# A change to a kernel

A Trainium2 kernel in raw Bass. Each change is traced through the code before it is run; then its result is given, and at the end why.

## The inputs

From the reference program:

~~~python
kernel_name = 'mk_perceiver_d4_seqx_r2_40ef1f'
~~~

The reference program's inputs, by name, type and shape:

~~~text
x: float32 [8, 64, 512]
ctx_1024: float32 [8, 512, 512]
mask_BxSxS2_ff0: float32 [8, 64, 512]
L0_xattn_Wq: float32 [512, 512]
L0_xattn_bq: float32 [512]
L0_xattn_Wk: float32 [512, 512]
L0_xattn_bk: float32 [512]
L0_xattn_Wv: float32 [512, 512]
L0_xattn_bv: float32 [512]
L0_xattn_Wo: float32 [512, 512]
L0_xattn_bo: float32 [512]
L0_attn_w_qkv: float32 [1536, 512]
L0_attn_w_proj: float32 [512, 512]
L0_ffn_ln_scale: float32 [512]
L0_ffn_ln_bias: float32 [512]
L0_ffn_gate_w: float32 [8, 512]
L0_ffn_Wg: float32 [8, 512, 1024]
L0_ffn_Wu: float32 [8, 512, 1024]
L0_ffn_Wd: float32 [8, 1024, 512]
L0_ffn_sWg: float32 [512, 1024]
L0_ffn_sWu: float32 [512, 1024]
L0_ffn_sWd: float32 [1024, 512]
L1_xattn_Wq: float32 [512, 512]
L1_xattn_Wk: float32 [512, 512]
L1_xattn_Wv: float32 [512, 512]
L1_xattn_Wo: float32 [512, 512]
L1_xattn_pre_g: float32 [512]
L1_xattn_pre_b: float32 [512]
L1_xattn_ln_g: float32 [512]
L1_xattn_ln_b: float32 [512]
L1_attn_in_proj_W: float32 [4096, 512]
L1_attn_in_proj_b: float32 [4096]
L1_attn_conv_w: float32 [1024, 4]
L1_attn_conv_b: float32 [1024]
L1_attn_dyn_W: float32 [96, 1024]
L1_attn_dyn_b: float32 [96]
L1_attn_dt_c: float32 [32]
L1_attn_selB_W: float32 [64, 1024]
L1_attn_selC_W: float32 [64, 1024]
L1_attn_seldt_W: float32 [32, 1024]
L1_attn_beta_W: float32 [32, 1024]
L1_attn_beta_b: float32 [32]
L1_attn_rg_W: float32 [32, 1024]
L1_attn_rg_b: float32 [32]
L1_attn_ug_W: float32 [32, 1024]
L1_attn_ug_b: float32 [32]
L1_attn_Q_W: float32 [2048, 1024]
L1_attn_out_W: float32 [512, 1024]
L1_attn_D: float32 [1024]
L1_attn_rms_w: float32 [512]
L1_attn_gn_w: float32 [1024]
L1_attn_gn_b: float32 [1024]
L1_ffn_gate_W: float32 [512, 4]
L1_ffn_gate_b: float32 [4]
L1_ffn_W1: float32 [4, 512, 512]
L1_ffn_b1: float32 [4, 512]
L1_ffn_g1: float32 [4, 512]
L1_ffn_be1: float32 [4, 512]
L1_ffn_W2: float32 [4, 512, 512]
L1_ffn_b2: float32 [4, 512]
L1_ffn_g2: float32 [4, 512]
L1_ffn_be2: float32 [4, 512]
L2_xattn_Wq: float32 [512, 512]
L2_xattn_bq: float32 [512]
L2_xattn_Wk: float32 [512, 512]
L2_xattn_bk: float32 [512]
L2_xattn_Wv: float32 [512, 512]
L2_xattn_bv: float32 [512]
L2_attn_ln1_g: float32 [2, 512]
L2_attn_ln1_b: float32 [2, 512]
L2_attn_wq: float32 [2, 512, 512]
L2_attn_bq: float32 [2, 512]
L2_attn_wk: float32 [2, 512, 512]
L2_attn_bk: float32 [2, 512]
L2_attn_wv: float32 [2, 512, 512]
L2_attn_bv: float32 [2, 512]
L2_attn_wo: float32 [2, 512, 512]
L2_attn_bo: float32 [2, 512]
L2_attn_ln2_g: float32 [2, 512]
L2_attn_ln2_b: float32 [2, 512]
L2_attn_w1: float32 [2, 512, 2048]
L2_attn_b1: float32 [2, 2048]
L2_attn_w2: float32 [2, 2048, 512]
L2_attn_b2: float32 [2, 512]
L2_attn_lnf_g: float32 [512]
L2_attn_lnf_b: float32 [512]
L2_ffn_Wg: float32 [512, 8]
L2_ffn_W1: float32 [8, 512, 2048]
L2_ffn_W2: float32 [8, 2048, 512]
L3_xattn_Wq: float32 [512, 512]
L3_xattn_bq: float32 [512]
L3_xattn_Wk: float32 [512, 512]
L3_xattn_bk: float32 [512]
L3_xattn_Wv: float32 [512, 512]
L3_xattn_bv: float32 [512]
L3_xattn_Wo: float32 [512, 512]
L3_xattn_bo: float32 [512]
L3_attn_Wq: float32 [512, 512]
L3_attn_bq: float32 [512]
L3_attn_Wk: float32 [512, 512]
L3_attn_bk: float32 [512]
L3_attn_Wv: float32 [512, 512]
L3_attn_bv: float32 [512]
L3_attn_Wo: float32 [512, 512]
L3_attn_bo: float32 [512]
L3_attn_W1: float32 [512, 2048]
L3_attn_b1: float32 [2048]
L3_attn_W2: float32 [2048, 512]
L3_attn_b2: float32 [512]
L3_attn_g1: float32 [512]
L3_attn_beta1: float32 [512]
L3_attn_g2: float32 [512]
L3_attn_beta2: float32 [512]
L3_ffn_gate_w: float32 [32, 512]
L3_ffn_gate_b: float32 [32]
L3_ffn_w1: float32 [32, 513, 2048]
L3_ffn_w2: float32 [32, 2049, 512]
~~~

## The kernel

This version passes the check below. Parts that the changes do not touch are left out, as marked.

~~~python
from contextlib import ExitStack, contextmanager
import numpy as np
import concourse.bass as bass
from concourse import mybir
F32 = mybir.dt.float32
ACT = mybir.ActivationFunctionType
ALU = mybir.AluOpType
X = mybir.AxisListType.X
P = 128
B, S, D = 8, 64, 512
N = B * S
T = N // P
C = D // P
# ... lines 14 to 19 left out
        self.sem, self.made, self.base = sem, 0, 0
    def up(self, n=1):
        self.made += n * Signal.times
        return self.sem, n
    def at(self, n):
        return self.sem, self.base + n
# ... lines 26 to 49 left out
        self.yT = self.sb("normed_features", [P, C, N])
        self.ident = self.sb("identity", [P, P])
        self.ones = self.sb("ones_rows", [P, P])
# ... lines 53 to 59 left out
        self.ps = ctx.enter_context(nc.psum_tensor("banks", [P, 8, 512], F32))
# ... lines 61 to 63 left out
    def local(self, **shapes):
        with ExitStack() as s:
            self.count += 1
            yield [s.enter_context(self.nc.sbuf_tensor(f"{n}_{self.count}", sh, F32)) for n, sh in shapes.items()]
# ... lines 68 to 95 left out
    made, x_landed, filled = m.sig("constants_made"), m.sig("x_landed"), m.fresh("slots_filled")
# ... lines 97 to 115 left out
        for dst, src in pairs:
# ... lines 117 to 122 left out
def normalise(m, dst, src, eps, rms=False, dstT=None, scale=None, bias=None, ahead=None, vectors=None):
    summed, ready, rooted = m.sig("moments_step"), m.sig("variance_ready"), m.sig("rstd_ready")
    normed, turned = m.sig("tile_normed"), m.sig("turned")
# ... lines 126 to 191 left out
    product, taken_a, taken_v = m.sig("features_product"), m.sig("features_taken_act"), m.sig("features_taken_dve")
# ... lines 193 to 240 left out
def linear_tokens(m, dst, srcT, w, buf, kchunks, brow=None, add=None, sent=None, ahead=None):
    landed, product = m.sig("weights_landed_0"), m.sig("tokens_product")
    with m.block() as block:
        there = (sent.sem, sent.made) if sent else landed.at(16)
        @block.sync
        def _(sp):
            if not sent:
                sp.dma_start(buf[:], w).then_inc(*landed.up(16))
            start_loads(sp, ahead)
        @block.tensor
        def _(pe):
            pe.wait_ge(*there)
            for t in range(T):
                for k in range(kchunks):
                    ins = pe.matmul(m.ps[:, t, :], srcT[:, k, t * P:(t + 1) * P], buf[:, k, :],
                                    start=(k == 0), stop=(k == kchunks - 1))
                ins.then_inc(*product.up())
        @block.vector
        def _(dve):
            step = Chain(dve, m.sig("tokens_step"))
            if brow is not None and add is not None:
                dve.wait_ge(*there)
                for t in range(T):
                    ins = dve.tensor_tensor(dst[:, t, :], add[:, t, :], brow[:, t, :] if brow is m.y else brow, ALU.add)
                step(ins)
            for t in range(T):
                dve.wait_ge(*product.at(t + 1))
                if add is not None:
                    dve.tensor_tensor(dst[:, t, :], m.ps[:, t, :], (add if brow is None else dst)[:, t, :], ALU.add)
                elif brow is not None:
                    dve.tensor_tensor(dst[:, t, :], m.ps[:, t, :], brow, ALU.add)
                else:
                    dve.tensor_copy(dst[:, t, :], m.ps[:, t, :])
# ... lines 274 to 281 left out
def cross_attention(m, oT, qT, hd, scale, wkb, wvb, ctxT, kbias=None, vbias=None, mask=None, clip=None, knorm=None,
                    ahead=None):
    J = D // hd // 2
    G = P // hd
    R = 4
# ... lines 287 to 293 left out
    projected, k_taken, v_taken, q_spread = s("kv_projected"), s("k_taken"), s("v_taken"), s("q_spread")
    scored, max_ready, exp_done, inverted, scaled = s("scored"), s("max_ready"), s("probs_exp"), s("sum_inverted"), s("probs_scaled")
    turned, turned_taken, attended, o_taken = s("probs_turned"), s("probs_turned_taken"), s("attended"), s("attended_taken")
# ... lines 297 to 301 left out
    with m.local(kT=[P, 2, C, SK], v=[P, 2, KC, D], qs=[P, 2, C, S],
# ... lines 303 to 306 left out
        ps = m.ps
# ... lines 308 to 385 left out
            def scores(par, g):
                for r in range(G):
                    rows = slice(hd * r, hd * r + hd)
                    for half in range(2):
                        c = 2 * g + half
                        ins = pe.matmul(ps[S * half:S * half + S, 2 + r, :], qs[rows, par, c, :], kT[rows, par, c, :],
                                        start=True, stop=True)
                ins.then_inc(*scored.up())
# ... lines 394 to 405 left out
            def attend(b, par, g):
                pe.wait_ge(*turned_taken.at(TBN + J * b + G * g + G))
                if g == 0:
                    pe.wait_ge(*v_taken.at(KC * b + KC))
                    pe.wait_ge(*o_taken.at(b + 1))
                for half in range(2):
                    c = 2 * g + half
                    for k in range(KC):
                        for r in range(G):
                            rows = slice(hd * r, hd * r + hd)
                            ins = pe.matmul(ps[rows, 6, c * S:(c + 1) * S], v[:, par, k, c * P + hd * r:c * P + hd * r + hd],
                                            prT[:, G * g + r, k, S * half:S * half + S],
                                            start=(k == 0), stop=(k == KC - 1))
                ins.then_inc(*attended.up())
# ... lines 420 to 447 left out
            def spread(b, par, first=False):
                if not first:
                    act.wait_ge(*scored.at(2 * b - 1))
                act.activation(qs[:, par, :, :], qT[:].rearrange("p c (b n) -> p b c n", b=B)[:, b, :, :], ACT.Copy)\
                   .then_inc(*q_spread.up())
# ... lines 453 to 462 left out
            def power(b, par, j):
                act.wait_ge(*max_ready.at(J * b + j + 1))
                src = sc[:, j % 2, :] if pre else ps[:, 2 + j % G, :]
                act.activation(pr[:, j % R, :], src, ACT.Exp, bias=col[:, par, j, 1:2],
                               scale=1.0 if mask is not None else scale,
                               accum_out=col[:, par, j, 2:3]).then_inc(*exp_done.up())
# ... lines 469 to 505 left out
        def _(dve):
# ... lines 507 to 521 left out
            def row_max(b, par, j, step, first=False):
                dve.wait_ge(*scored.at(2 * b + j // G + 1))
                src = ps[:, 2 + j % G, :]
# ... lines 525 to 531 left out
                if pre:
                    src = sc[:, j % 2, :]
# ... lines 534 to 536 left out
            def invert(b, par, j):
                dve.wait_ge(*exp_done.at(J * b + j + 1))
                dve.reciprocal(col[:, par, j, 3:4], col[:, par, j, 2:3]).then_inc(*inverted.up())
            def take_v(b, par, r):
                dve.wait_ge(*projected.at(UN * b + C + r + 1))
                if vbias is None:
                    dve.tensor_copy(v[:, par, r, :], ps[:, r % 2, :]).then_inc(*v_taken.up())
                else:
                    dve.tensor_tensor(v[:, par, r, :], ps[:, r % 2, :], vbias, ALU.add).then_inc(*v_taken.up())
# ... lines 546 to 557 left out
            def body(b, par, last, step):
                end = last and par == 1
                for j in range(J):
                    dve.wait_ge(*turned.at(J * b + j + 1))
                    dve.tensor_copy(prT[:, j % RP, :, :], ps[:, TB[j % 2], :].rearrange("p (k n) -> p k n", k=KC))\
                       .then_inc(*turned_taken.up())
# ... lines 564 to 569 left out
                    if not end:
                        for u in range(U * j, U * j + U):
                            if u >= C:
                                take_v(b + 1, 1 - par, u - C)
                    if j + 2 < J:
                        invert(b, par, j + 2)
                    elif not end:
                        invert(b + 1, 1 - par, j + 2 - J)
                dve.wait_ge(*attended.at(2 * b + 2))
                ins = dve.tensor_copy(oT[:].rearrange("p c (b n) -> p b c n", b=B)[:, b, :, :],
# ... lines 580 to 725 stand in the diff
    with m.local(qT=[P, C, N], oT=[P, C, N], w=[P, C, D], bv=[P, D], bo=[P, D], b=[P, 2, C],
                 wkb=[P, C, D], wvb=[P, C, D], ctxT=[P, 2, C, SK]) as (qT, oT, w, bv, bo, b, wkb, wvb, ctxT):
        normalise(m, m.y, m.x, 1e-5, dstT=m.yT, ahead=(
            vectors, (w[:], d["L0_xattn_Wq"]), (b[:, 0, :], d["L0_xattn_bq"]), (b[:, 1, :], d["L0_xattn_bk"]),
            (bv[:], d["L0_xattn_bv"].partition_broadcast(P)), (bo[:], d["L0_xattn_bo"].partition_broadcast(P))))
        linear_features(m, [(qT, None, w, m.yT, b[:, 0, :], ACT.Identity)], sent=vectors,
                        ahead=first_loads(m, wkb, wvb, ctxT, d["L0_xattn_Wk"], d["L0_xattn_Wv"]))
        cross_attention(m, oT, qT, 32, 32 ** -0.5, wkb, wvb, ctxT, b[:, 1, :], bv[:],
                        mask=d["mask"], ahead=(out_sent, (w[:], d["L0_xattn_Wo"])))
        linear_tokens(m, m.x, oT, None, w, C, bo[:], m.x, sent=out_sent)
# ... lines 736 to 750 stand in the diff
    with m.local(qT=[P, C, N], oT=[P, C, N], w=[P, C, D], bv=[P, D], bo=[P, D], b=[P, 2, C],
                 wkb=[P, C, D], wvb=[P, C, D], ctxT=[P, 2, C, SK]) as (qT, oT, w, bv, bo, b, wkb, wvb, ctxT):
        normalise(m, m.y, m.x, 1e-5, dstT=m.yT, ahead=(
            vectors, (w[:], d["L3_xattn_Wq"]), (b[:, 0, :], d["L3_xattn_bq"]), (b[:, 1, :], d["L3_xattn_bk"]),
            (bv[:], d["L3_xattn_bv"].partition_broadcast(P)), (bo[:], d["L3_xattn_bo"].partition_broadcast(P))))
        linear_features(m, [(qT, None, w, m.yT, b[:, 0, :], ACT.Identity)], sent=vectors,
                        ahead=first_loads(m, wkb, wvb, ctxT, d["L3_xattn_Wk"], d["L3_xattn_Wv"]))
        cross_attention(m, oT, qT, 32, 32 ** -0.5, wkb, wvb, ctxT, b[:, 1, :], bv[:],
                        ahead=(out_sent, (w[:], d["L3_xattn_Wo"])))
        linear_tokens(m, m.x, oT, None, w, C, bo[:], m.x, sent=out_sent)
def gate_scores(m, weights, srcT, E, brow=None, sent=None, ahead=None):
    scored = m.sig("gate_scored")
    with m.block() as block:
        send(block, ahead)
        @block.tensor
        def _(pe):
            pe.wait_ge(sent.sem, sent.made)
# ... lines 768 to 773 left out
            ins.then_inc(*scored.up())
def route(m, w, E, k, before, normal, eps=0.0, renormal=True):
    step_s, centred, powered = m.sig("route_step"), m.sig("route_centred"), m.sig("route_exp")
    with m.local(sc=[P, T, E], one=[P, T], cmp=[P, T, E, E], eq=[P, T, E, E], sel=[P, T, E]) as \
            (sc, one, cmp, eq, sel), m.block() as block:
        @block.scalar
        def _(act):
            act.wait_ge(*centred.at(1))
            act.activation(sc[:], sc[:], ACT.Exp).then_inc(*powered.up())
        @block.vector
        def _(dve):
            step = Chain(dve, step_s)
            wide = lambda a: a.unsqueeze(2).to_broadcast([P, T, E])
            step(dve.tensor_copy(sc[:], m.ps[:, 0, 0:T * E].rearrange("p (t e) -> p t e", t=T)))
            step(dve.tensor_reduce(one[:], sc[:], X, ALU.max))
            dve.tensor_tensor(sc[:], sc[:], wide(one[:]), ALU.subtract).then_inc(*centred.up())
            dve.wait_ge(*powered.at(1))
# ... lines 791 to 809 left out
def L0_ffn(m):
    d, E, F = m.d, 8, 1024
    FC = F // P
    H, HALF = 64, 512
# ... lines 814 to 817 left out
    R = 8
    s = m.sig
    vectors = s("gate_vectors")
    landed = [s(f"unit_landed{r}") for r in range(R)]
    made, centred, powered, step_s = s("sort_constants"), s("route_centred"), s("route_exp"), s("route_step")
    var_ready, rooted, scored = s("gate_var"), s("gate_rstd"), s("gate_scored")
# ... lines 824 to 829 left out
    turned, act_took, dve_took = s("slot_h_turned"), s("slot_hT_act"), s("slot_hT_dve")
    down_done, o_taken, back = s("slot_down"), s("slot_o_taken"), [m.fresh(f"rows_back{t}") for t in range(T)]
# ... lines 832 to 853 left out
    with m.local(ring=[P, R, C * F], gw=[P, C, E], gws=[P, 2, C, E], ln=[P, 2, C], before=[P, E, E], place=[P, E]) as \
            (ring, gw, gws, ln, before, place):
        def rows_of(u, k):
            return ring[:, u % R, :].rearrange("p (k f) -> p k f", k=k)
        def pairs_of(u):
            name, slot = units[u]
            if name == "up":
                part = ring[:, u % R, :].rearrange("p (two k f) -> p two k f", two=2, k=C)
                cols = slice(HALF * slot, HALF * slot + HALF)
# ... lines 863 to 874 left out
        with m.local(hs=[P, FC, N], xt=[P, 2, D], xT=[P, 2, C, P], sg=[P, 2, HALF], h=[P, F], hT=[P, FC, P], o=[P, 2, D],
                     w=[P, T, E], sc=[P, T, E], sel=[P, T, E], pos=[P, T, E], tmp=[P, T, E], one=[P, T],
                     cmp=[P, T, E, E], eq=[P, T, E, E], tri=[P, P], full=[P, P], nb=[P, 5, E], least=[P, 2, T],
                     share=[P, 2, T], marks=[1, 2 * E], idf=[1, 2 * E]) as \
# ... lines 879 to 1190 left out
    vectors, out_sent = m.sig("vectors_and_Wq"), m.sig("Wo_sent")
    with m.local(qT=[P, C, N], oT=[P, C, N], w=[P, C, D], pre=[P, 2, C], ln=[P, 2, C], rows=[P, 2, D],
                 wkb=[P, C, D], wvb=[P, C, D], ctxT=[P, 2, C, SK]) as (qT, oT, w, pre, ln, rows, wkb, wvb, ctxT):
# ... lines 1194 to 1205 left out
        product, gelu_done, step_s = m.sig("tokens_product"), m.sig("gelu_done"), m.sig("gelu_step")
# ... lines 1207 to 1230 left out
    turned = m.sig("turned")
# ... lines 1232 to 1246 left out
    vectors, first_sent = s("gate_vectors"), s("first_expert_sent")
    w1_landed, w2_landed = s("e1_landed"), s("e2_landed")
    first, second, var_ready, rooted = s("e_first"), s("e_second"), s("e_var"), s("e_rstd")
    hidden, normed, turned, relued, step_s = s("e_hidden_normed"), s("e_normed"), s("e_turned"), s("e_relu"), s("e_step")
    with m.local(w=[P, T, E], gw=[P, C, E], gb=[1, E], before=[P, E, E], w1=[P, C, D], w2=[P, C, D], h=[P, T, D],
                 o=[P, T, D], hT=[P, C, N], b1=[P, E, D], b2=[P, E, D], g1=[P, E, C], be1=[P, E, C], g2=[P, E, D],
                 be2=[P, E, D]) as (w, gw, gb, before, w1, w2, h, o, hT, b1, b2, g1, be1, g2, be2):
# ... lines 1254 to 1360 left out
def L2_xattn(m):
    d = m.d
    scale = (D / 16) ** 0.5
    s = m.sig
    ctxt_landed, ctx_landed = [s("pair_ctxT_landed0"), s("pair_ctxT_landed1")], [s("pair_ctx_landed0"), s("pair_ctx_landed1")]
    scored, max_ready, powered, scaled = s("pair_scored"), s("pair_max_ready"), s("pair_exp"), s("pair_scaled")
    turned, taken, attended, o_taken, step_s = s("pair_turned"), s("pair_turned_taken"), s("pair_attended"), s("pair_attended_taken"), s("pair_step")
    biased, o_turned = s("pair_bias_scored"), s("pair_output_turned")
    with m.local(qT=[P, C, N], q2T=[P, C, N], w=[P, C, D], w2=[P, C, D], b=[P, 2, C], bv=[P, D],
# ... lines 1370 to 1373 left out
        vectors, k_sent = s("vectors_and_Wq"), s("Wk_sent")
# ... lines 1375 to 1381 left out
        with m.local(pr=[P, 2, SK], prT=[P, 2, KC, P], o=[P, 2, D],
# ... lines 1383 to 1393 left out
            def _(pe):
# ... lines 1395 to 1399 left out
                def scores(t):
                    pe.wait_ge(*ctxt_landed[t % 2].at(16 * (t // 2)))
                    if t >= 2:
                        pe.wait_ge(*powered.at(t - 1))
                    for c in range(C):
                        for half in range(2):
                            ins = pe.matmul(ps[64 * half:64 * half + 64, t % 2, :],
                                            q2T[:, c, t * P + 64 * half:t * P + 64 * half + 64],
                                            ctxT[:, t % 2, half, c, :], start=(c == 0), stop=(c == C - 1))
                    ins.then_inc(*scored.up())
                def turn_probs(t):
                    pe.wait_ge(*powered.at(t + 1))
                    if t >= 2:
                        pe.wait_ge(*taken.at(t - 1))
                    for k in range(KC):
                        ins = pe.transpose(ps[:, 2 + t % 2, k * P:(k + 1) * P], pr[:, t % 2, k * P:(k + 1) * P],
                                           m.ident[:])
                    ins.then_inc(*turned.up())
                def attend(t):
                    pe.wait_ge(*ctx_landed[t % 2].at(16 * (t // 2)))
                    pe.wait_ge(*taken.at(t + 1))
                    if t >= 2:
                        pe.wait_ge(*scaled.at(t - 1))
                    for k in range(KC):
                        for half in range(2):
                            ins = pe.matmul(ps[64 * half:64 * half + 64, 4 + t % 2, :],
                                            prT[:, t % 2, k, 64 * half:64 * half + 64], ctx[:, t % 2, half, k, :],
                                            start=(k == 0), stop=(k == KC - 1))
                    ins.then_inc(*attended.up())
                def turn_output(t):
                    pe.wait_ge(*scaled.at(t + 1))
                    if t >= 1:
                        pe.wait_ge(*o_taken.at(t))
                    for c in range(C):
                        ins = pe.transpose(ps[:, 6, c * P:(c + 1) * P], o[:, t % 2, c * P:(c + 1) * P], m.ident[:])
                    ins.then_inc(*o_turned.up())
# ... lines 1436 to 1446 left out
            def _(act):
                def power(t):
                    act.wait_ge(*max_ready.at(t + 1))
                    if t >= 2:
                        act.wait_ge(*turned.at(t - 1))
                    act.activation(pr[:, t % 2, :], ps[:, t % 2, :], ACT.Exp, bias=col[:, t, 2:3], scale=scale,
                                   accum_out=col[:, t, 3:4]).then_inc(*powered.up())
                def take_output(t):
                    act.wait_ge(*o_turned.at(t + 1))
                    act.activation(m.yT[:, :, t * P:(t + 1) * P], ps[:, 6, :].rearrange("p (c n) -> p c n", c=C),
                                   ACT.Copy).then_inc(*o_taken.up())
# ... lines 1458 to 1466 left out
            def _(dve):
                step = Chain(dve, step_s)
                def row_max(t):
                    dve.wait_ge(*scored.at(t + 1))
# ... lines 1471 to 1474 left out
                def take_probs(t):
                    dve.wait_ge(*turned.at(t + 1))
                    dve.tensor_copy(prT[:, t % 2, :, :], ps[:, 2 + t % 2, :].rearrange("p (k n) -> p k n", k=KC))\
                       .then_inc(*taken.up())
                def scale_output(t):
                    step(dve.reciprocal(col[:, t, 4:5], col[:, t, 3:4]))
                    dve.wait_ge(*attended.at(t + 1))
                    if t >= 2:
                        dve.wait_ge(*o_turned.at(t - 1))
# ... lines 1484 to 1489 left out
                for t in range(T):
                    take_probs(t)
                    if t + 2 < T:
                        row_max(t + 2)
                    scale_output(t)
        linear_tokens(m, m.x, m.yT, None, w, C, bv[:], m.x, sent=vectors)
def transformer_layer(m, z, n, ln1, wq, bq, wk, bk, wv, bv, wo, bo, ln2, w1, b1, w2, b2, act, allowed=None, rope=None):
    d = m.d
    FF = 2048
    q_sent, v_sent, out_sent, ffn_sent = m.sig("Wq_sent"), m.sig("Wv_sent"), m.sig("Wo_sent"), m.sig("ffn_weights_sent")
# ... lines 1500 to 1508 stand in the diff
                (wqo[:], d[wq]), (bvr[:], d[bv].partition_broadcast(P)), (bor[:], d[bo].partition_broadcast(P)),
                *([(bound[:], d[allowed])] if allowed else []),
                *([(perm[:], d["rope_turn"]), (trig[:], d["rope_trig"])] if rope else [])))
# ... lines 1512 to 1526 stand in the diff
    turned, sin_s, cos_s = m.sig("pairs_turned"), m.sig("sin_multiplied"), m.sig("cos_multiplied")
    with m.local(tmp=[P, 2 * C, N]) as (tmp,), m.block() as block:
        over = lambda a: a.unsqueeze(1).to_broadcast([P, B, S])
        part = lambda n: (qT, kT)[n // C][:, n % C, :].rearrange("p (b s) -> p b s", b=B)
        by_batch = lambda a: a.rearrange("p (b s) -> p b s", b=B)
        @block.tensor
        def _(pe):
            for n in range(2 * C):
                pe.matmul(m.ps[:, n, :], perm[:], (qT, kT)[n // C][:, n % C, :], start=True, stop=True)\
                  .then_inc(*turned.up())
        @block.gpsimd
        def _(pool):
            for n in range(2 * C):
                pool.wait_ge(*turned.at(n + 1))
                pool.tensor_tensor(part(n), part(n), over(trig[:, 0, :]), ALU.mult).then_inc(*cos_s.up())
        @block.vector
        def _(dve):
            for n in range(2 * C):
                dve.wait_ge(*turned.at(n + 1))
# ... lines 1546 to 1551 left out
def L2_attn(m):
    normalise(m, m.y, m.x, 1e-5)
    with m.local(n=[P, T, D]) as (n,):
        for i in range(2):
            g = lambda a: f"L2_attn_{a}_{i}"
            transformer_layer(m, m.y, n, (g("ln1_g"), g("ln1_b")), g("wq"), g("bq"), g("wk"), g("bk"), g("wv"), g("bv"),
                              g("wo"), g("bo"), (g("ln2_g"), g("ln2_b")), g("w1"), g("b1"), g("w2"), g("b2"), ACT.Gelu,
                              allowed="strided")
        with m.local(rows=[P, 2, D]) as (rows,):
# ... lines 1561 to 1563 left out
            with m.block() as block:
                @block.vector
                def _(dve):
                    step = Chain(dve, scaled)
                    over = lambda a: a.unsqueeze(1).to_broadcast([P, T, D])
                    dve.wait_ge(rows_sent.sem, rows_sent.made)
# ... lines 1570 to 1575 left out
    with m.local(n=[P, T, D]) as (n,):
# ... lines 1577 to 1579 left out
def L2_ffn(m):
# ... lines 1581 to 1583 left out
    vectors = s("switch_vectors")
    w1_landed = [[s(f"switch_w1_landed{odd}{i}") for i in range(4)] for odd in range(2)]
    w2_landed = [s(f"switch_w2_landed{i}") for i in range(4)]
    with m.local(xT=[P, C, E + 1, SL], cmbT=[P, E, N], wa=[P, 2, 4, C, 512], wb=[P, 4, 4, D]) as (xT, cmbT, wa, wb):
        with m.local(w=[P, T, E], gw=[P, C, E], before=[P, E, E], earlier=[P, P], place=[P, CAP], one=[P, T, E],
# ... lines 1589 to 1597 left out
            chosen, counted, step_s, dispatched = s("chosen"), s("counted"), s("dispatch_step"), s("dispatched")
            gathered, gathered_taken, weighed, c_turned = s("gathered"), s("gathered_taken"), s("weighed"), s("combine_turned")
            zeroed, c_taken = s("dispatch_zeroed"), s("combine_turned_taken")
# ... lines 1601 to 1662 left out
        up_done, gelu_done, turned, mine_ready = s("switch_up"), s("switch_gelu"), s("switch_turned"), s("switch_mine_ready")
        taken = [s("switch_turned_taken_dve"), s("switch_turned_taken_act")]
        down_done, o_taken, combined, cleared = s("switch_down"), s("switch_o_taken"), s("switch_combined"), s("switch_cleared")
        HALF = 64
        with m.local(mine=[P, 2, C, SL], cm=[P, 2, N], hq=[P, 2, 512], hT=[P, 2, 512], o=[P, 2, D]) as \
# ... lines 1668 to 1764 left out
    vectors = s("last_vectors")
    with m.local(kept=[E, B, S], mT=[P, C, E + 1, B], oT=[P, C, B, E], b1c=[P, E, FC], b2c=[P, E, C],
                 wa=[P, 2, Q, F], wb=[P, 2, Q, Q, D], fold=[P, B], gw=[P, C, E], gb=[E, 1]) as \
# ... lines 1768 to 1775 left out
        scored, centred, powered, step_s = s("gate_scored"), s("route_centred"), s("route_exp"), s("route_step")
        kept_ready, k_turned, kt_taken, merged, merged_taken = s("kept_ready"), s("kept_turned"), s("kept_turned_taken"), s("merged"), s("merged_taken")
        with m.local(sc=[E, B, S], left=[E, B, S], top=[E, B, 8], one=[E, B], keptT=[P, T, E]) as \
# ... lines 1779 to 1842 left out
        biased, h_ready, parts_copied, summed, o_taken = s("last_biased"), s("last_h_ready"), s("last_parts_copied"), s("last_summed"), s("last_o_taken")
        mine_ready, zeroed = s("last_mine_ready"), s("last_zeroed")
        with m.local(hq=[P, 512], pre=[P, FC, B], h=[P, FC, B4], part=[P, D],
                     mine=[P, 2, C, B4]) as (hq, pre, h, part, mine):
# ... lines 1847 to 1924 left out
        o_turned, o_copied, given = s("experts_turned"), s("experts_turned_taken"), s("given_back")
        with m.local(o=[E, B, D]) as (o,), m.block() as block:
# ... lines 1927 to 1954 left out
    with m.local(pairs=[P, 6, NC, N], va=[P, NC, N], u=[P, NC, N], W=[P, NC, 512], vecs=[P, 8, NC], convw=[P, NC, 4],
                 inb=[P, 4 * NC], rmsw=[P, C]) as (pairs, va, u, W, vecs, convw, inb, rmsw):
# ... lines 1957 to 1959 left out
        out_sent = s("out_weights_sent")
        vectors, k_sent, small_sent = s("vectors_and_V"), s("K0_sent"), s("small_sent")
# ... lines 1962 to 1969 left out
        small = SmallParts(pairs, W)
# ... lines 1971 to 1977 left out
        with m.local(quantT=[P, 2, N], qw=[P, 2, NC, P], mean=[P, P]) as (quantT, qw, mean):
# ... lines 1979 to 1984 left out
        linear_tokens(m, m.x, va, None, W, NC, m.y, m.x, sent=out_sent)
def convolution(m, u, v, w, vecs):
    NC = 8
    done, step_s = m.sig("convolved"), m.sig("conv_step")
# ... lines 1989 to 2006 left out
class SmallParts:
    def __init__(self, pairs, W):
        H, NC = 32, 8
# ... lines 2010 to 2199 left out
def L1_scan(m, pairs, q, u, qw):
    NC = 8
    CB = NC * B
# ... lines 2203 to 2294 left out
def L1_gate_and_norm(m, y, u, z, squares, zw, mean, z_landed, vecs, inb, ahead):
    NC, CB = 8, 8 * B
# ... lines 2297 to 2381 left out
def _lay_out(inputs):
# ... lines 2383 to 2452 left out
    NC, H = 8, 32
# ... lines 2454 to 2461 left out
    L = "L1_attn_"
# ... lines 2463 to 2474 left out
    Q = np.stack([g["L1_attn_Q_W"][0::2], g["L1_attn_Q_W"][1::2]])
# ... lines 2476 to 2503 left out
~~~

## The check

Each version is built for the chip and then run in the instruction-level simulator with its race detector on. The run must end, and the outputs must be finite and agree with the reference within bounds. A version can fail by a data race, a semaphore race, a deadlock, NaN or inf, wrong values, a read of memory that it has not written, or a refusal by the build. The simulator fills memory that was never written with NaN and refuses most reads of bytes that still belong to an earlier tile.

## Change 1, to the kernel above

~~~diff
--- before.py
+++ after.py
@@ -580,146 +580,249 @@
                                       ps[:, 6, 0:C * S].rearrange("p (c n) -> p c n", c=C))
                 ins.then_inc(*o_taken.up())
             run(dve, body, 2 * ((2 if pre else 1) * J + (2 if knorm else 0)))
-def self_attention(m, oT, qT, kT, v, scale, clip=None, bound=None, custom=False, ahead=None):
-    H, hd, R = 16, 32, 4
+def attention(m, z, qT, kT, wv, wo, v_sent, out_sent, scale, vrow=None, orow=None, clip=None, bound=None, custom=False,
+              ahead=None):
+    H, hd, R, H2 = 16, 32, 4, 8
+    W = hd if custom else hd + 1
     s = m.sig
-    scored, scores_taken, step_s = s("self_scored"), s("self_scores_taken"), s("self_step")
-    centred, powered, inverted, zeroed = s("self_centred"), s("self_exp"), s("self_sum_inverted"), s("self_zeroed")
-    probs_ready = s("self_probs_ready")
-    turned, turned_taken = s("self_turned"), s("self_turned_taken")
-    attended, o_taken = s("self_attended"), s("self_attended_taken")
-    with m.local(sc=[P, 3, H, S], bd=[P, 2, H, P], prT=[P, 2, H, P], col=[P, 3, 3, H]) as (sc, bd, prT, col), \
+    scored, scores_taken, centred, powered = s("self_scored"), s("self_scores_taken"), s("self_centred"), s("self_exp")
+    v_done, v_taken, v_ready = s("self_values"), s("self_values_taken"), s("self_value_extras")
+    turned, turned_taken, attended, normed = s("self_turned"), s("self_turned_taken"), s("self_attended"), s("self_normed")
+    o_turned, o_taken, product, added, step_s = s("self_o_turned"), s("self_o_taken"), s("self_product"), s("self_added"), s("self_step")
+    with m.local(sc=[P, 2, H, S], prT=[P, 2, H2, P], v=[P, B, H2, W], o=[P, 2, D], oT=[P, 2, C, P], col=[P, T, 4, H],
+                 vbias=[P, H2, hd], edge=[P, S], mix=[P, D]) as (sc, prT, v, o, oT, col, vbias, edge, mix), \
             m.block() as block:
         ps = m.ps
         send(block, ahead)
+        parity = lambda a: a.rearrange("p (i q n) -> p q i n", q=2, n=hd)
         @block.gpsimd
         def _(pool):
-            pool.memset(bd[:], 0.0).then_inc(*zeroed.up())
+            if not custom:
+                pool.memset(v[:, :, :, hd:hd + 1], 1.0).then_inc(*v_ready.up())
+            if vrow is not None:
+                pool.wait_ge(v_sent.sem, v_sent.made)
+                for q in range(2):
+                    rows = slice(64 * q, 64 * q + 64)
+                    if q or not custom:
+                        pool.wait_ge(*v_ready.at(q + (0 if custom else 1)))
+                    pool.tensor_copy(vbias[rows], parity(vrow)[rows, q]).then_inc(*v_ready.up())
         @block.tensor
         def _(pe):
             def scores(t):
-                if t >= 1:
-                    pe.wait_ge(*scores_taken.at(2 * t))
-                for h in range(H):
-                    rows = slice(hd * (h % R), hd * (h % R) + hd)
-                    ins = pe.matmul(ps[:, h % R, (h // R) * P:(h // R) * P + P],
-                                    qT[rows, h // R, t * P:(t + 1) * P], kT[rows, h // R, t * P:(t + 1) * P],
-                                    start=True, stop=True)
+                if t:
+                    pe.wait_ge(*scores_taken.at(t))
+                for c in range(R):
+                    for side in range(2):
+                        cols = slice(t * P + S * side, t * P + S * side + S)
+                        for r in range(R):
+                            rows = slice(hd * r, hd * r + hd)
+                            ins = pe.matmul(ps[S * side:S * side + S, r, c * S:(c + 1) * S], qT[rows, c, cols], kT[rows, c, cols],
+                                            start=True, stop=True)
                 ins.then_inc(*scored.up())
-            def turn_probs(t):
-                pe.wait_ge(*probs_ready.at(t + 1))
-                for g in range(R):
-                    n = R * t + g
-                    if n >= 2:
-                        pe.wait_ge(*turned_taken.at(n - 1))
-                    for k in range(R):
-                        ins = pe.transpose(ps[:, 4 + g % 2, k * P:(k + 1) * P], bd[:, t % 2, R * g + k, :], m.ident[:])
-                    ins.then_inc(*turned.up())
+            def values(t):
+                for i in range(2):
+                    b = 2 * t + i
+                    for k in range(C):
+                        for q in range(2):
+                            ins = pe.matmul(ps[64 * q:64 * q + 64, 4 + t, 256 * i:256 * i + 256], m.yT[:, k, b * S:(b + 1) * S],
+                                            parity(wv[:, k, :])[:, q], start=(k == 0), stop=(k == C - 1))
+                ins.then_inc(*v_done.up())
+            def turn_probs(t, g):
+                if g == 0:
+                    pe.wait_ge(*powered.at(t + 1))
+                if t == 0 and g == 0:
+                    pe.wait_ge(*v_taken.at(1))
+                else:
+                    pe.wait_ge(*turned_taken.at(2 * t + g))
+                for i in range(R):
+                    pair = sc[:, t % 2, 8 * g + 2 * i:8 * g + 2 * i + 2, :].rearrange("p h n -> p (h n)")
+                    ins = pe.transpose(ps[:, 4, i * P:(i + 1) * P], pair, m.ident[:])
+                ins.then_inc(*turned.up())
             def attend(t):
-                pe.wait_ge(*turned_taken.at(R * t + R))
-                if t >= 1:
-                    pe.wait_ge(*o_taken.at(t))
-                for n in range(H):
-                    r, c = n // R, n % R
-                    h = R * c + r
-                    ins = pe.matmul(ps[hd * r:hd * r + hd, 6, c * P:(c + 1) * P], v[:, t, hd * h:hd * h + hd],
-                                    prT[:, t % 2, n, :], start=True, stop=True)
+                pe.wait_ge(*turned_taken.at(2 * t + 2))
+                if t:
+                    pe.wait_ge(*normed.at(t))
+                else:
+                    pe.wait_ge(*v_taken.at(T))
+                    if not custom:
+                        pe.wait_ge(*v_ready.at(1))
+                for i in range(H2):
+                    for side in range(2):
+                        for q in range(2):
+                            keys = slice(64 * q, 64 * q + 64)
+                            ins = pe.matmul(ps[S * side:S * side + S, 5 + q, W * i:W * i + W],
+                                            prT[keys, t % 2, i, S * side:S * side + S], v[keys, 2 * t + side, i, :],
+                                            start=True, stop=True)
+                if custom:
+                    for side in range(2):
+                        for q in range(2):
+                            keys = slice(64 * q, 64 * q + 64)
+                            ins = pe.matmul(ps[S * side:S * side + S, 5 + q, 256:512], m.ones[keys, 0:S],
+                                            v[keys, 2 * t + side, :, :].rearrange("p i n -> p (i n)"), start=True, stop=True)
                 ins.then_inc(*attended.up())
+            def turn_output(t):
+                pe.wait_ge(*normed.at(t + 1))
+                if t:
+                    pe.wait_ge(*added.at(t))
+                for c in range(C):
+                    ins = pe.transpose(ps[:, 7, c * P:(c + 1) * P], o[:, t % 2, c * P:(c + 1) * P], m.ident[:])
+                ins.then_inc(*o_turned.up())
+            def project(t):
+                pe.wait_ge(*o_taken.at(t + 1))
+                if t == 0:
+                    pe.wait_ge(out_sent.sem, out_sent.made)
+                for k in range(C):
+                    ins = pe.matmul(ps[:, 7, :], oT[:, t % 2, k, :], wo[:, k, :], start=(k == 0), stop=(k == C - 1))
+                ins.then_inc(*product.up())
             scores(0)
+            pe.wait_ge(v_sent.sem, v_sent.made)
+            values(0)
+            values(1)
             scores(1)
-            for t in range(T):
-                turn_probs(t)
-                if t + 2 < T:
-                    scores(t + 2)
-                    attend(t)
-            attend(T - 2)
-            attend(T - 1)
+            values(2)
+            turn_probs(0, 0)
+            values(3)
+            turn_probs(0, 1)
+            scores(2)
+            attend(0)
+            for t in range(T - 1):
+                turn_probs(t + 1, 0)
+                turn_output(t)
+                turn_probs(t + 1, 1)
+                project(t)
+                if t + 3 < T:
+                    scores(t + 3)
+                attend(t + 1)
+            turn_output(T - 1)
+            project(T - 1)
         @block.scalar
         def _(act):
-            def take_scores(t):
-                act.wait_ge(*scored.at(t + 1))
-                if t >= 3:
-                    act.wait_ge(*probs_ready.at(t - 2))
-                for half in range(2):
-                    rows = slice(64 * half, 64 * half + 64)
-                    src = ps[rows, 0:R, :].rearrange("p r (c n) -> p r c n", c=R)[:, :, :, 64 * half:64 * half + 64]
-                    act.activation(sc[rows, t % 3, :, :].rearrange("p (r c) n -> p r c n", r=R), src, ACT.Copy,
-                                   scale=scale).then_inc(*scores_taken.up())
             def power(t):
                 act.wait_ge(*centred.at(t + 1))
-                act.activation(sc[:, t % 3, :, :], sc[:, t % 3, :, :], ACT.Exp).then_inc(*powered.up())
-            def take_turned(t):
-                for g in range(R):
-                    act.wait_ge(*turned.at(R * t + g + 1))
-                    if g == 0 and t >= 2:
-                        act.wait_ge(*attended.at(t - 1))
-                    act.activation(prT[:, t % 2, R * g:R * g + R, :].rearrange("p g n -> p (g n)"), ps[:, 4 + g % 2, :],
-                                   ACT.Copy).then_inc(*turned_taken.up())
-            take_scores(0)
+                act.activation(sc[:, t % 2, :, :], sc[:, t % 2, :, :], ACT.Exp, scale=scale).then_inc(*powered.up())
+            def take_turned(t, g):
+                act.wait_ge(*turned.at(2 * t + g + 1))
+                if g == 0 and t >= 2:
+                    act.wait_ge(*attended.at(t - 1))
+                act.activation(prT[:, t % 2, R * g:R * g + R, :].rearrange("p g n -> p (g n)"), ps[:, 4, :], ACT.Copy)\
+                   .then_inc(*turned_taken.up())
+            def take_output(t):
+                act.wait_ge(*o_turned.at(t + 1))
+                if t >= 2:
+                    act.wait_ge(*product.at(t - 1))
+                act.activation(oT[:, t % 2, :, :].rearrange("p c n -> p (c n)"), ps[:, 7, :], ACT.Copy).then_inc(*o_taken.up())
             power(0)
-            for t in range(T):
-                if t + 1 < T:
-                    take_scores(t + 1)
-                take_turned(t)
-                if t + 1 < T:
-                    power(t + 1)
+            power(1)
+            take_turned(0, 0)
+            take_turned(0, 1)
+            power(2)
+            for t in range(T - 1):
+                take_turned(t + 1, 0)
+                take_output(t)
+                take_turned(t + 1, 1)
+                if t + 3 < T:
+                    power(t + 3)
+            take_output(T - 1)
         @block.vector
         def _(dve):
             step = Chain(dve, step_s)
-            def wide(a):
-                return a.unsqueeze(2).to_broadcast([P, H, S])
-            def rows_of(a):
-                return a.unsqueeze(1).to_broadcast([P, H, S])
+            heads = lambda a: a.rearrange("p (c r) n -> p r c n", r=R)
+            cells = lambda a: a.rearrange("p (c r) -> p r c", r=R)
             def centre(t):
-                w = sc[:, t % 3, :, :]
-                dve.wait_ge(*scores_taken.at(2 * t + 2))
-                if clip is not None:
-                    step(dve.scalar_tensor_tensor(w, w, -clip, rows_of(bound), ALU.max, ALU.min))
-                elif bound is not None:
-                    step(dve.tensor_tensor(w, w, rows_of(bound), ALU.min))
-                step(dve.tensor_reduce(col[:, t % 3, 0, :], w, X, ALU.max))
-                dve.tensor_tensor(w, w, wide(col[:, t % 3, 0, :]), ALU.subtract).then_inc(*centred.up())
-            def finish(t):
-                w = sc[:, t % 3, :, :]
+                w = sc[:, t % 2, :, :]
+                raw = ps[:, 0:R, 0:R * S].rearrange("p r (c n) -> p r c n", n=S)
+                top = col[:, t, 0, :]
+                dve.wait_ge(*scored.at(t + 1))
+                if t >= 2:
+                    dve.wait_ge(*turned.at(2 * t - 2))
+                if bound is None:
+                    step(dve.tensor_reduce(cells(top), raw, X, ALU.max))
+                    ins = dve.tensor_tensor(heads(w), raw, cells(top).unsqueeze(3).to_broadcast([P, R, R, S]), ALU.subtract)
+                    ins.then_inc(*scores_taken.up())
+                    dve.wait_ge(*scores_taken.at(t + 1))
+                    dve.sem_inc(*centred.up())
+                    return
+                for c in range(R):
+                    own = heads(w)[:, :, c, :]
+                    limit = edge[:].unsqueeze(1).to_broadcast([P, R, S])
+                    if clip is not None:
+                        ins = dve.scalar_tensor_tensor(own, raw[:, :, c, :], -clip / scale, limit, ALU.max, ALU.min)
+                    else:
+                        ins = dve.tensor_tensor(own, raw[:, :, c, :], limit, ALU.min)
+                ins.then_inc(*scores_taken.up())
+                dve.wait_ge(*scores_taken.at(t + 1))
+                step(dve.tensor_reduce(top, w, X, ALU.max))
+                dve.tensor_tensor(w, w, top.unsqueeze(2).to_broadcast([P, H, S]), ALU.subtract).then_inc(*centred.up())
+            def take_values(t):
+                dve.wait_ge(*v_done.at(t + 1))
+                dst = v[:, 2 * t:2 * t + 2, :, 0:hd]
+                src = ps[:, 4 + t, :].rearrange("p (b i n) -> p b i n", b=2, n=hd)
+                if vrow is None:
+                    dve.tensor_copy(dst, src).then_inc(*v_taken.up())
+                else:
+                    if t == 0:
+                        dve.wait_ge(*v_ready.at(2 if custom else 3))
+                    dve.tensor_tensor(dst, src, vbias[:].unsqueeze(1).to_broadcast([P, 2, H2, hd]), ALU.add)\
+                       .then_inc(*v_taken.up())
+            def add_up(t):
+                if not custom:
+                    return
+                total, small = col[:, t, 0, :], col[:, t, 1, :]
                 dve.wait_ge(*powered.at(t + 1))
-                step(dve.tensor_reduce(col[:, t % 3, 1, :], w, X, ALU.add))
+                step(dve.tensor_reduce(total.rearrange("p (q i) -> p i q", q=2),
+                                       sc[:, t % 2, :, :].rearrange("p (i q) n -> p i q n", q=2), X, ALU.add))
+                step(dve.tensor_scalar(small, total, 1e-6, 1e-8, ALU.add, ALU.mult))
+                step(dve.scalar_tensor_tensor(col[:, t, 2, :], small, float(S), total, ALU.mult, ALU.add))
+                step(dve.reciprocal(col[:, t, 3, :], col[:, t, 2, :]))
+            def normalise_output(t):
+                raw = ps[:, 5:7, 0:H2 * W].rearrange("p q (i n) -> p q i n", n=W)
+                dst = parity(o[:, t % 2, :])
+                inverse = col[:, t, 3, :].rearrange("p (q i) -> p q i", q=2)
+                spread = lambda a: a.unsqueeze(3).to_broadcast([P, 2, H2, hd])
                 if custom:
-                    step(dve.tensor_scalar(col[:, t % 3, 1, :], col[:, t % 3, 1, :], 1e-6, None, ALU.add))
-                if custom:
-                    step(dve.reciprocal(col[:, t % 3, 2, :], col[:, t % 3, 1, :]))
-                    step(dve.tensor_tensor(w, w, wide(col[:, t % 3, 2, :]), ALU.mult))
-                    step(dve.tensor_reduce(col[:, t % 3, 1, :], w, X, ALU.add))
-                    step(dve.tensor_scalar(col[:, t % 3, 1, :], col[:, t % 3, 1, :], S * 1e-8, None, ALU.add))
-                    dve.reciprocal(col[:, t % 3, 2, :], col[:, t % 3, 1, :]).then_inc(*inverted.up())
-                else:
-                    dve.reciprocal(col[:, t % 3, 2, :], col[:, t % 3, 1, :]).then_inc(*inverted.up())
-                dve.wait_ge(*inverted.at(t + 1))
+                    small = col[:, t, 1, :]
+                    dve.wait_ge(*attended.at(t + 1))
+                    part = parity(mix[:])
+                    step(dve.tensor_tensor(part, ps[:, 5:7, 256:512].rearrange("p q (i n) -> p q i n", n=hd),
+                                           spread(small.rearrange("p (q i) -> p q i", q=2)), ALU.mult))
+                    step(dve.tensor_tensor(part, part, raw, ALU.add))
+                    if t >= 2:
+                        dve.wait_ge(*o_turned.at(t - 1))
+                    dve.tensor_tensor(dst, part, spread(inverse), ALU.mult).then_inc(*normed.up())
+                    return
+                dve.wait_ge(*attended.at(t + 1))
+                step(dve.reciprocal(inverse, raw[:, :, :, hd]))
                 if t >= 2:
-                    dve.wait_ge(*turned.at(R * t - R))
-                if t == 0:
-                    dve.wait_ge(*zeroed.at(1))
-                for half in range(2):
-                    rows = slice(64 * half, 64 * half + 64)
-                    dst, src = bd[rows, t % 2, :, 64 * half:64 * half + 64], sc[rows, t % 3, :, :]
-                    inverse = col[rows, t % 3, 2, :].unsqueeze(2).to_broadcast([64, H, S])
-                    if custom:
-                        ins = dve.scalar_tensor_tensor(dst, src, 1e-8, inverse, ALU.add, ALU.mult)
-                    else:
-                        ins = dve.tensor_tensor(dst, src, inverse, ALU.mult)
-                ins.then_inc(*probs_ready.up())
-            def take_output(t):
-                dve.wait_ge(*attended.at(t + 1))
-                dve.tensor_copy(oT[:, :, t * P:(t + 1) * P],
-                                ps[:, 6, :].rearrange("p (c n) -> p c n", c=C)).then_inc(*o_taken.up())
+                    dve.wait_ge(*o_turned.at(t - 1))
+                dve.tensor_tensor(dst, raw[:, :, :, 0:hd], spread(inverse), ALU.mult).then_inc(*normed.up())
+            def add(t):
+                dve.wait_ge(*product.at(t + 1))
+                dve.tensor_tensor(z[:, t, :], ps[:, 7, :], z[:, t, :], ALU.add).then_inc(*added.up())
+            if bound is not None:
+                step(dve.tensor_scalar(edge[:], bound, 1.0 / scale, None, ALU.mult) if clip is not None else
+                     dve.tensor_copy(edge[:], bound))
             centre(0)
-            finish(0)
-            for t in range(T):
-                if t + 1 < T:
-                    centre(t + 1)
-                    finish(t + 1)
-                if t >= 1:
-                    take_output(t - 1)
-            take_output(T - 1)
+            take_values(0)
+            take_values(1)
+            centre(1)
+            take_values(2)
+            take_values(3)
+            if orow is not None:
+                dve.wait_ge(out_sent.sem, out_sent.made)
+                for t in range(T):
+                    ins = dve.tensor_tensor(z[:, t, :], z[:, t, :], orow, ALU.add)
+                step(ins)
+            add_up(0)
+            centre(2)
+            normalise_output(0)
+            add(0)
+            add_up(1)
+            centre(3)
+            for t in range(1, T):
+                if t >= 2:
+                    add_up(t)
+                normalise_output(t)
+                add(t)
 def L0_xattn(m):
     d = m.d
     vectors, out_sent = m.sig("vectors_and_Wq"), m.sig("Wo_sent")
@@ -736,15 +839,14 @@
 def L0_attn(m):
     d = m.d
     q_sent, v_sent, out_sent = m.sig("Wq_and_masks_sent"), m.sig("Wv_sent"), m.sig("Wo_sent")
-    with m.local(qT=[P, C, N], kT=[P, C, N], v=[P, T, D], w=[P, C, D], w2=[P, C, D], w3=[P, C, D],
-                 bound=[P, S]) as (qT, kT, v, w, w2, w3, bound):
+    with m.local(qT=[P, C, N], kT=[P, C, N], w=[P, C, D], w2=[P, C, D], w3=[P, C, D],
+                 bound=[P, S]) as (qT, kT, w, w2, w3, bound):
         normalise(m, m.y, m.x, 1e-5, dstT=m.yT, ahead=(q_sent, (w[:], d["L0_attn_w_q"]), (bound[:], d["causal"])))
         linear_features(m, [(qT, None, w, m.yT, None, ACT.Identity),
                             (kT, d["L0_attn_w_k"], w2, m.yT, None, ACT.Identity)], sent=q_sent,
                         ahead=(v_sent, (w3[:], d["L0_attn_w_v"])))
-        linear_tokens(m, v, m.yT, None, w3, C, sent=v_sent, ahead=(out_sent, (w[:], d["L0_attn_w_proj"])))
-        self_attention(m, m.yT, qT, kT, v, 32 ** -0.5, 100.0, bound[:], custom=True)
-        linear_tokens(m, m.x, m.yT, None, w, C, add=m.x, sent=out_sent)
+        attention(m, m.x, qT, kT, w3, w, v_sent, out_sent, 32 ** -0.5, clip=100.0, bound=bound[:], custom=True,
+                  ahead=(out_sent, (w[:], d["L0_attn_w_proj"])))
 def L3_xattn(m):
     d = m.d
     vectors, out_sent = m.sig("vectors_and_Wq"), m.sig("Wo_sent")
@@ -1500,9 +1602,9 @@
     second_sent = m.sig("ffn_second_sent")
     with m.local(wa=[P, C, FF], wb=[P, FF // P, D], cols2=[P, 2, C], b1c=[P, FF // P], b2r=[P, D]) as \
             (wa, wb, cols2, b1c, b2r):
-        with m.local(qT=[P, C, N], kT=[P, C, N], v=[P, T, D], wqo=[P, C, D], wkk=[P, C, D], cols=[P, 6, C],
+        with m.local(qT=[P, C, N], kT=[P, C, N], wqo=[P, C, D], wkk=[P, C, D], cols=[P, 6, C],
                      bvr=[P, D], bor=[P, D], bound=[P, S], trig=[P, 2, S], perm=[P, P]) as \
-                (qT, kT, v, wqo, wkk, cols, bvr, bor, bound, trig, perm):
+                (qT, kT, wqo, wkk, cols, bvr, bor, bound, trig, perm):
             wvv = wb[:, 0:C, :]
             normalise(m, n, z, 1e-5, dstT=m.yT, scale=cols[:, 0, :], bias=cols[:, 1, :], vectors=q_sent, ahead=(
                 q_sent, *[(cols[:, i, :], d[a]) for i, a in enumerate((ln1[0], ln1[1], bq, bk))],
@@ -1512,15 +1614,18 @@
             linear_features(m, [(qT, None, wqo, m.yT, cols[:, 2, :], ACT.Identity),
                                 (kT, d[wk], wkk, m.yT, cols[:, 3, :], ACT.Identity)], sent=q_sent,
                             ahead=(v_sent, (wvv, d[wv])))
-            linear_tokens(m, v, m.yT, None, wvv, C, bvr[:], sent=v_sent, ahead=(out_sent, (wqo[:], d[wo])))
             if rope:
                 rotate(m, qT, kT, perm, trig)
-            ahead = (ffn_sent, (cols2[:, 0, :], d[ln2[0]]), (cols2[:, 1, :], d[ln2[1]]), (b1c[:], d[b1]),
-                     (b2r[:], d[b2].partition_broadcast(P)), (wa[:], d[w1]))
-            self_attention(m, m.yT, qT, kT, v, 32 ** -0.5, None, bound[:] if allowed else None, ahead=ahead)
-            linear_tokens(m, z, m.yT, None, wqo, C, bor[:], z, sent=out_sent, ahead=(second_sent, (wb[:], d[w2])))
+            rest = slice(C, FF // P)
+            ahead = [(out_sent, (wqo[:], d[wo])),
+                     (ffn_sent, (cols2[:, 0, :], d[ln2[0]]), (cols2[:, 1, :], d[ln2[1]]), (b1c[:], d[b1]),
+                      (b2r[:], d[b2].partition_broadcast(P)), (wa[:], d[w1])),
+                     (second_sent, (wb[:, rest], d[w2][:, rest]))]
+            attention(m, z, qT, kT, wvv, wqo, v_sent, out_sent, 32 ** -0.5, bvr[:], bor[:],
+                      bound=bound[:] if allowed else None, ahead=ahead)
         with m.local(h=[P, FF // P, N]) as (h,):
-            normalise(m, n, z, 1e-5, dstT=m.yT, scale=cols2[:, 0, :], bias=cols2[:, 1, :], vectors=ffn_sent)
+            normalise(m, n, z, 1e-5, dstT=m.yT, scale=cols2[:, 0, :], bias=cols2[:, 1, :], vectors=ffn_sent,
+                      ahead=(second_sent, (wvv, d[w2][:, 0:C])))
             linear_features(m, [(h, None, wa, m.yT, b1c, act)], sent=ffn_sent)
             linear_tokens(m, z, h, None, wb, FF // P, b2r[:], z, sent=second_sent)
 def rotate(m, qT, kT, perm, trig):
~~~

### Trace

1. Hunks.
- Hunk 1 replaces `self_attention` by `attention`, one block holding V projection, scores, softmax, attend and output projection. Locals `sc`, `prT`, `v`, `o`, `oT`, `col`, `vbias`, `edge`, `mix`. Banks: 0-3 scores, 4-7 values, then 4 transposed probabilities, 5-6 attend, 7 output turn and projection. New signals `v_done`, `v_taken`, `v_ready`, `normed`, `o_turned`, `product`, `added`.
- Hunk 2: `L0_attn` drops `v` and calls `attention` with `custom=True`, `clip=100.0`.
- Hunk 3: `transformer_layer` drops `v`.
- Hunk 4: `ahead` becomes a list of three groups; the `wb` load is split into `rest` and `wvv`.

2. Space. T=4, C=4. Locals per partition: `sc` 8192, `prT` 8192, `v` 8×8×33×4=8448, `o` 4096, `oT` 4096, `col` 1024, `vbias` 1024, `edge` 256, `mix` 2048: 37376 bytes. The old locals were 12288+16384+16384+576 plus the outer `v` 8192. The total shrinks.

3. `send(block, ahead)` now gets a list, and the function also defines its own `@block.gpsimd`. `send` and `start_loads` are left out, so this cannot be decided.

4. Queue orders and deadlock.
PE: s0, val0, val1, s1, val2, tp00, val3, tp01, s2, at0, tp10, to0, tp11, pj0, s3, at1, tp20, to1, tp21, pj1, at2, tp30, to2, tp31, pj2, at3, to3, pj3.
ACT: pw0, pw1, tt00, tt01, pw2, tt10, out0, tt11, pw3, tt20, out1, tt21, tt30, out2, tt31, out3.
DVE: c0, tv0, tv1, c1, tv2, tv3, au0, c2, no0, add0, au1, c3, no1, add1, au2, no2, add2, au3, no3, add3.
c2 waits `scored` 3 and `turned` 2; s2 follows tp01, which needs tt00, which follows pw1, which needs c1: met. pw2 needs c2. tp10 needs `powered` 2 and `turned_taken` 2. to0 needs no0, which needs at0 (`v_taken` 4): met. tp11 needs tt10, behind pw2: met. add0 needs pj0, which needs out0. s3 needs `scores_taken` 3 from c2. c3 needs s3 and `turned` 4. at1 needs `turned_taken` 4 and `normed` 1. tp20 needs `powered` 3; to1 needs no1 and `added` 1; tt20 sits behind pw3, which c3 releases. The last trips: au3 needs `powered` 4, no3 needs at3, to3 needs `normed` 4 and `added` 3. No cycle appears.

5. PSUM bank reuse.
Bank 4: val0 writes, tv0 reads, tp00 waits `v_taken.at(1)`; later turns wait `turned_taken.at(2 * t + g)`, the previous copy out.
Banks 5-6: val1 and val2 write; at0 waits `v_taken.at(T)`; later attends wait `normed.at(t)`. In the custom path the reads of columns 256:512 are stepped ahead of the `normed` increment.
Bank 7: val3, read by tv3; to0 waits `normed` 1, and at0 before it waited `v_taken` 4. pj(t) waits `o_taken.at(t + 1)`; to(t) waits `added.at(t)`.
Banks 0-3: s(t) waits `scores_taken.at(t)`, raised on the last PSUM reader in `centre`. The row tiles r write separate banks in `scores`, and q picks bank `5 + q` in `attend`, as the Trainium skill's PSUM page demands for different row tiles. A transpose into bank 4 overlaps no other row tile's write there.

6. Accumulation groups in `values`. For fixed i the groups q=0 and q=1 occupy partitions 0:64 and 64:128, different quadrants. Group i=1 starts after i=0 has had all four k; its start clears bits but leaves data. The sums stand.

7. `sc` slots: does a reader stay unordered against a rewrite? Slot 0: c0 writes, pw0 rewrites in place, tp00 and tp01 read, au0 reads after `powered` 1. c2 waits `turned.at(2)`, and au0's reduce is stepped before it. Slot 1 likewise with au1 before c3. au2 reads slot 0 after `powered` 3, au3 slot 1 after `powered` 4, with no later writer. pw2 follows c2 through `centred`. The four partial writes in the bound path are disjoint, and the wait on `scores_taken.at(t + 1)` is tied to the last only; the passing `linear_tokens` steps its last instruction in the same form, and ordering there depends on in-order completion in the FIFO vector queue. In the unbound path `dve.sem_inc` follows the explicit wait for the subtract.

8. Other buffers.
`prT` slot: tt(t,0) waits `attended.at(t - 1)`, that is at(t-2); tt(t,1) follows it on ACT and after tp(t,1).
`o` slot: `o_turned.at(t - 1)`. `oT` slot: `product.at(t - 1)`.
`mix`: the last instruction of no0 reads `part`; no1's first instruction rewrites it. no1 waits `attended` 2, and at1 waited `normed` 1, raised by that reader: ordered through PE.
`col[:, t, 0]`: `top` is read by c(t)'s subtract (raises `centred`), then overwritten as `total` after `powered.at(t + 1)`: ordered. Each t has its own row.
`z`: the `orow` adds are stepped before add0. `m.yT` is only read.
`v`: the memset of column 32 and the DVE writes of columns 0:32 are disjoint elements; at0 waits for both. `v_ready`: memset gives 1, q=0 waits 1, q=1 waits 2, tv0 waits 3; each increment is serialized. `vrow` is read after `v_sent`, though `bvr` arrives under `q_sent`, already waited on by PE in the earlier `linear_features` block. `edge` reads `bound` from the same group and is stepped.

9. Head mapping. Head h=4c+r sits in bank r, columns 64c. `heads` writes index 4c+r. `pair` for g,i holds heads 8g+2i and +1; its transpose puts partition 64q+key, free 128 tokens, into `prT` index 4g+i, so head=2·index+q. `parity(wv)` column = 64i+32q+n gives head 2i+q on partitions 64q, keys of batch b. `attend` uses batch 2t+side with query columns 64·side. Output in bank 5+q, columns W·i, at most 264 of 512; `parity(o)` restores 64i+32q+n. `cells(top)` matches c·4+r. `inverse` is laid out (q i), and `total` is written as q·8+i: consistent.

10. Arithmetic. Clip: max(raw, -100/scale), min with bound/scale, exp with `scale`: equal to the old form. Non-clip uses unscaled `bound` as a minimum; a large mask still gives exp near 0 and a large allowed limit stays inactive, though the values in `_lay_out` are left out. Custom: old p'=e/(Z+1e-6), result (p'+1e-8)/(Σp'+64e-8). Multiplying through by Z+1e-6: (e+small)/(Z+64·small) with small=(Z+1e-6)·1e-8. The new code gives (e·V+small·ΣV)/(total+64·small), where ΣV comes from `m.ones[keys, 0:S]`. Equal, provided `ones_rows` is all ones on those partitions; its fill is left out. With W=32, `raw` takes 0:256 and ΣV 256:512, no overlap.

11. Operand legality. Each DVE instruction has at most one PSUM tensor input. Patterns have partition plus three dims in `tensor_tensor` and `tensor_reduce`; the `scalar_tensor_tensor` uses were cut to two free dims. The `total` reduce has a three-dim input and matching [p,i,q] output. The moving operand in `values` is strided, 256 columns. Pool touches only SBUF, same partitions both sides.

12. Weights. `wqo` and `w` receive Wo inside this block; their last readers, `linear_features`, are in earlier blocks, and pj0 waits `out_sent`. `wb[:, rest]` is disjoint from `wvv`; `wvv` is reloaded in the next block, and `linear_tokens` waits the full `second_sent.made`.

13. Weighing. No printed line shows a certain fault. The riskiest access is the rewrite of `mix` and banks 5-6, closed by `pe.wait_ge(*normed.at(t))`. Residual risk lies in `send` with a list, the content of `m.ones`, and two increments into `second_sent` across blocks. The version is forecast to pass.

Verdict before the run: it passes the check (chance of passing: 66 in 100).

### Result

The version passed the check. It also gave the right result on a Trainium2 chip.

## Why change 1 passed

A near version failed with a data race:

~~~text
RaceCondition: Serialization hazard (Pool instruction with Q7 core 4 writing SBUF partitions 64-79 then Pool instruction with Q7 core 0 writing SBUF partitions 64-79): the earlier instruction is Pool instruction #112 and engine Pool is only synchronized with Pool instructions through #111 when the current instruction issues; two Q7 cores both reading, or both writing, the same 16 SBUF partitions at the same time can corrupt data and hang the Pool engine (seen on trn2 hardware). Make the Pool engine wait for the earlier instruction's completion before it issues the current one.
Earlier instruction:
[cut]
~~~

From that version to this one:

~~~diff
--- before.py
+++ after.py
@@ -604,4 +604,6 @@
                 for q in range(2):
                     rows = slice(64 * q, 64 * q + 64)
+                    if q or not custom:
+                        pool.wait_ge(*v_ready.at(q + (0 if custom else 1)))
                     pool.tensor_copy(vbias[rows], parity(vrow)[rows, q]).then_inc(*v_ready.up())
         @block.tensor
~~~

The most fragile place was the Pool queue of `attention` when `custom` is false. `pool.memset(v[:, :, :, hd:hd + 1], 1.0)` covers all 128 partitions, and two copies into `vbias[rows]` follow, on rows 0:64 and 64:128. The bytes are disjoint, yet the near version failed.

The rule comes from the message: two Q7 cores must not both write, or both read, the same 16 partitions at once, so the later instruction waits for completion. The likely pair is the memset (core 4 on 64-79, #112) and the q=1 copy (core 0 on 64-79).

`pool.wait_ge(*v_ready.at(q + (0 if custom else 1)))` closes it. The q=0 copy waits for 1, raised by the memset. The q=1 copy waits for 2, so the three instructions run one at a time. The old `pool.memset(bd[:], 0.0)` was the only Pool instruction printed in its function.

The Trainium skill's GPSIMD Engine Reference says consecutive Pool instructions are no barrier between cores. The near version on a chip: not run.

The trace in hindsight. Steps 4 to 10 closed the deadlock, bank, layout and arithmetic risks and carried the forecast.

Step 8 counted the `v_ready` waits correctly (1, 2, 3) but read them as semaphore bookkeeping, not as the guard between Q7 cores. Step 11's "same partitions both sides" never asked which core writes rows 64:128. Step 13 ranked `mix` and banks 5-6 as riskiest, while the near run points at the Pool queue.

Steps 3 and 10 rested on left-out lines. The pass settles most of them for these inputs: `send` accepts a list, and the unscaled `bound` and the split `second_sent` loads give values within the bounds. It hardly tests `m.ones`, whose term is weighted by `small`, about 1e-8 of the row sum.

To carry over. When a change puts several Pool instructions in a row with different partition ranges, such as 0:128 and then 64:128, check that each waits on the earlier one's completion semaphore, even where the bytes written are disjoint.
